# Runtime test for unsorted destinations, with a counting-sort fallback ahead of the visit schedule

A Trainium2 kernel in raw Bass, reviewed for correctness before it was run.

## The reference

~~~python
import numpy as np
import jax
import jax.numpy as jnp
def _softmax(x, axis=-1):
    return jax.nn.softmax(x, axis=axis)
def _gelu(x):
    return jax.nn.gelu(x, approximate=True)
def _silu(x):
    return jax.nn.silu(x)
def _sigmoid(x):
    return jax.nn.sigmoid(x)
def _layernorm(x, axis=-1, eps=1e-05):
    m = jnp.mean(x, axis=axis, keepdims=True)
    v = jnp.var(x, axis=axis, keepdims=True)
    return (x - m) / jnp.sqrt(v + eps)
def _scatter_add(tgt, idx, src, axis=0):
    return tgt.at[idx].add(src)
def _segment_sum(src, seg, n):
    return jax.ops.segment_sum(src, seg, n)
kernel_name = 'mk_gnn_resnorm_d2_gnn_r8_f32ec6'
def setup_inputs(seed: int=0):
    np.random.seed(seed)
    _w = jnp.asarray
    def _rec_inputs():
        import jax
        import jax.numpy as jnp
        _gk = jax.random.key(seed)
        x = -0.0003713 + 1 * jax.random.normal(jax.random.fold_in(_gk, 1), (6250, 256), jnp.float32)
        _s = jax.random.randint(jax.random.fold_in(_gk, 2), (50000,), 0, 6250, jnp.int32)
        _d = jax.random.randint(jax.random.fold_in(_gk, 3), (50000,), 0, 6250, jnp.int32)
        _loop = jnp.arange(6250, dtype=jnp.int32)
        src = jnp.concatenate([_s, _d, _loop])
        dst = jnp.concatenate([_d, _s, _loop])
        _o = jnp.argsort(dst, stable=True)
        src = src[_o]
        dst = dst[_o]
        edge_weight1 = jax.random.uniform(jax.random.fold_in(_gk, 12), (106250, 1), jnp.float32, 0.0, 0.999998)
        return (x, src, dst, edge_weight1)
    x, src, dst, edge_weight1 = _rec_inputs()
    def _L0_gnn_setup():
        import jax, jax.numpy as jnp
        import numpy as np
        N_NODES = 6250
        DIM_H = 256
        N_EDGES = 100000
        LN_EPS = 1e-05
        def _layer_norm(x, g, b):
            mu = jnp.mean(x, axis=-1, keepdims=True)
            var = jnp.mean(jnp.square(x - mu), axis=-1, keepdims=True)
            return (x - mu) * jax.lax.rsqrt(var + LN_EPS) * g + b
        key = jax.random.key(seed)
        ks = jax.random.split(key, 12)
        d = DIM_H
        def lin(k, fan_in, fan_out):
            lim = 1.0 / np.sqrt(fan_in)
            kw, kb = jax.random.split(k)
            W = jax.random.uniform(kw, (fan_in, fan_out), jnp.float32, -lim, lim)
            b = jax.random.uniform(kb, (fan_out,), jnp.float32, -lim, lim)
            return (W, b)
        h = jax.random.normal(ks[0], (N_NODES, d), jnp.float32)
        e = jax.random.randint(ks[1], (2, N_EDGES), 0, N_NODES, jnp.int64)
        d2 = jax.random.uniform(ks[2], (N_EDGES, 1), jnp.float32)
        mW1, mb1 = lin(ks[3], 2 * d + 1, d)
        mW2, mb2 = lin(ks[4], d, d)
        ln_g = jnp.ones((d,), jnp.float32)
        ln_b = jnp.zeros((d,), jnp.float32)
        uW1, ub1 = lin(ks[5], 2 * d, d)
        uW2, ub2 = lin(ks[6], d, d)
        return {'h': h, 'e': e, 'd2': d2, 'mW1': mW1, 'mb1': mb1, 'ln_g': ln_g, 'ln_b': ln_b, 'mW2': mW2, 'mb2': mb2, 'uW1': uW1, 'ub1': ub1, 'uW2': uW2, 'ub2': ub2}
    _L0_gnn_all = _L0_gnn_setup()
    _L0_gnn_in = {k: v for k, v in _L0_gnn_all.items() if k in ('mW1', 'mb1', 'ln_g', 'ln_b', 'mW2', 'mb2', 'uW1', 'ub1', 'uW2', 'ub2')}
    del _L0_gnn_all
    def _L1_gnn_setup():
        import jax, jax.numpy as jnp
        import numpy as np
        DIM = 256
        HIDDEN = 256
        NUM_ENT = 25000
        NUM_TRI = 25000
        NUM_EDGES = 75000
        key = jax.random.key(seed)
        k1, k2, k3, k4, k5 = jax.random.split(key, 5)
        entity_emb = jax.random.normal(k1, (NUM_ENT, DIM), dtype=jnp.float32)
        src_idx = jax.random.randint(k2, (NUM_EDGES,), 0, NUM_ENT, dtype=jnp.int64)
        dst_idx = jax.random.randint(k3, (NUM_EDGES,), 0, NUM_TRI, dtype=jnp.int64)
        entity_triangle_index = jnp.stack([src_idx, dst_idx], axis=0)
        bound = 1.0 / np.sqrt(DIM)
        W = jax.random.uniform(k4, (HIDDEN, DIM), minval=-bound, maxval=bound, dtype=jnp.float32)
        b = jax.random.uniform(k5, (HIDDEN,), minval=-bound, maxval=bound, dtype=jnp.float32)
        return {'entity_emb': entity_emb, 'entity_triangle_index': entity_triangle_index, 'num_triangles': NUM_TRI, 'W': W, 'b': b}
    _L1_gnn_all = _L1_gnn_setup()
    _L1_gnn_in = {k: v for k, v in _L1_gnn_all.items() if k in ('W', 'b')}
    del _L1_gnn_all
    return {'x': x, 'src': src, 'dst': dst, 'edge_weight1': edge_weight1, 'L0_gnn_mW1': _L0_gnn_in['mW1'], 'L0_gnn_mb1': _L0_gnn_in['mb1'], 'L0_gnn_ln_g': _L0_gnn_in['ln_g'], 'L0_gnn_ln_b': _L0_gnn_in['ln_b'], 'L0_gnn_mW2': _L0_gnn_in['mW2'], 'L0_gnn_mb2': _L0_gnn_in['mb2'], 'L0_gnn_uW1': _L0_gnn_in['uW1'], 'L0_gnn_ub1': _L0_gnn_in['ub1'], 'L0_gnn_uW2': _L0_gnn_in['uW2'], 'L0_gnn_ub2': _L0_gnn_in['ub2'], 'L1_gnn_W': _L1_gnn_in['W'], 'L1_gnn_b': _L1_gnn_in['b']}
def reference(x, src, dst, edge_weight1, L0_gnn_mW1, L0_gnn_mb1, L0_gnn_ln_g, L0_gnn_ln_b, L0_gnn_mW2, L0_gnn_mb2, L0_gnn_uW1, L0_gnn_ub1, L0_gnn_uW2, L0_gnn_ub2, L1_gnn_W, L1_gnn_b):
    import jax
    import jax.numpy as jnp
    def _L0_gnn_ref(h, e, d2, mW1, mb1, ln_g, ln_b, mW2, mb2, uW1, ub1, uW2, ub2):
        import jax, jax.numpy as jnp
        import numpy as np
        N_NODES = 6250
        DIM_H = 256
        N_EDGES = 100000
        LN_EPS = 1e-05
        def _layer_norm(x, g, b):
            mu = jnp.mean(x, axis=-1, keepdims=True)
            var = jnp.mean(jnp.square(x - mu), axis=-1, keepdims=True)
            return (x - mu) * jax.lax.rsqrt(var + LN_EPS) * g + b
        ei, ej = (e[0], e[1])
        hi = h[ei]
        hj = h[ej]
        x = jnp.concatenate((hi, hj, d2), axis=-1)
        msg = jax.nn.silu(x @ mW1 + mb1)
        msg = _layer_norm(msg, ln_g, ln_b)
        msg = jax.nn.silu(msg @ mW2 + mb2)
        agg = jax.ops.segment_sum(msg, ei, num_segments=h.shape[0])
        y = jnp.concatenate((h, agg), axis=-1)
        y = jax.nn.silu(y @ uW1 + ub1) @ uW2 + ub2
        return h + y
    def _L1_gnn_ref(entity_emb, entity_triangle_index, num_triangles, W, b):
        import jax, jax.numpy as jnp
        import numpy as np
        DIM = 256
        HIDDEN = 256
        NUM_ENT = 25000
        NUM_TRI = 25000
        NUM_EDGES = 75000
        src_idx = entity_triangle_index[0]
        dst_idx = entity_triangle_index[1]
        msgs = entity_emb[src_idx]
        agg = jax.ops.segment_sum(msgs, dst_idx, num_segments=num_triangles)
        counts = jax.ops.segment_sum(jnp.ones((src_idx.shape[0],), dtype=entity_emb.dtype), dst_idx, num_segments=num_triangles)
        agg = jnp.where(counts[:, None] > 0, agg / jnp.maximum(counts, 1.0)[:, None], agg)
        tri_out = jax.nn.relu(agg @ W.T + b)
        return tri_out
    edge_index = jnp.stack([src, dst])
    x = _layernorm(x + _L0_gnn_ref(x, edge_index, edge_weight1, L0_gnn_mW1, L0_gnn_mb1, L0_gnn_ln_g, L0_gnn_ln_b, L0_gnn_mW2, L0_gnn_mb2, L0_gnn_uW1, L0_gnn_ub1, L0_gnn_uW2, L0_gnn_ub2), axis=-1)
    x = _layernorm(x + _L1_gnn_ref(x, edge_index, 6250, L1_gnn_W, L1_gnn_b), axis=-1)
    return x
_drawn_inputs = setup_inputs
def setup_inputs(seed=0):
    import zlib
    import numpy as np
    out = dict(_drawn_inputs(seed))
    spreads = {'L0_gnn_ln_g': (1.0, 0.2), 'L0_gnn_ln_b': (0.0, 0.1)}
    factors = {'edge_weight1': 43.935, 'L0_gnn_mb1': 3.034, 'L0_gnn_ub1': 8.0, 'L0_gnn_ub2': 3.058}
    for name, (base, spread) in spreads.items():
        noise = np.random.default_rng([zlib.crc32(name.encode()), seed]).standard_normal(out[name].shape)
        drawn = base * np.exp(spread * noise) if base else spread * noise
        out[name] = jnp.asarray(drawn.astype(out[name].dtype))
    for name, factor in factors.items():
        out[name] = (out[name] * factor).astype(out[name].dtype)
    return out
~~~

## The kernel before

This version passed the check below.

Parts that the change does not touch are left out, as marked.

~~~python
import concourse.bass as bass
from concourse import mybir
from contextlib import ExitStack
N = 6250
D = 256
E = 106250
P = 128
H = D // P
LN_EPS = 1e-5
QT = 4
TILES = -(-E // P)
CHUNKS = -(-TILES // P)
FULL = E // P
REST = E - FULL * P
NB = 125
BLOCKS = N // NB
QUADS = -(-(TILES + BLOCKS - 1) // QT)
VISITS = QUADS * QT
ROWS = N + NB
PAD = N
SUMROWS = 50 * P
TABLES = QT
PARTS = 3
CW = D + 1
ROUND = 1.5 * 2.0 ** 23
MAGIC = 0x5F3759DF
NEWTON = 3
NEWTON_OPS = 4 + 3 * NEWTON
assert BLOCKS * NB == N and SUMROWS >= N + P and REST > 0 and NB + PARTS == P and D == 256
def gnn(nc, x, src, dst, edge_w, mW1, mb1, ln_g, ln_b, mW2, mb2, uW1, ub1, uW2, ub2, W, b, out):
    f32, i32, bf16 = mybir.dt.float32, mybir.dt.int32, mybir.dt.bfloat16
    ALU = mybir.AluOpType
    ACT = mybir.ActivationFunctionType
    AX = mybir.AxisListType
    p_tab = nc.dram_tensor("p_tab", (ROWS, D), f32, kind="Internal").ap()
    x1_tab = nc.dram_tensor("x1_tab", (ROWS, D), f32, kind="Internal").ap()
    sums = [nc.dram_tensor(f"sum_{r}", (SUMROWS, D), f32, kind="Internal").ap() for r in range(TABLES)]
    with ExitStack() as ctx:
        def sb(name, shape, dt=f32):
            return ctx.enter_context(nc.sbuf_tensor(name, shape, dt))
        def sem(name):
            return ctx.enter_context(nc.semaphore(name))
        ident = sb("ident", [P, P])
        identh = sb("identh", [P, P], bf16)
        lower = sb("lower", [P, P])
        nextp = sb("nextp", [P, P])
        wrap = sb("wrap", [P, P])
        zeros = sb("zeros", [P, D])
        ones = sb("ones", [P, P], bf16)
        onesf = sb("onesf", [P, P])
        nodes = sb("nodes", [P, NB], bf16)
        w1 = sb("w1", [P, 2 * H, D])
        w2 = sb("w2", [P, H, D])
        u1 = sb("u1", [P, 2 * H, D])
# ... lines 55 to 124 left out
        scr = sb("scr", [P, QT, P])
        idx = sb("idx", [P, 2, QT], i32)
        key = sb("key", [P, 2, QT])
        keyh = sb("keyh", [P, 2, 2, QT], bf16)
        dup = sb("dup", [P, 2, QT])
        dif = sb("dif", [P, 2, QT, 2])
        sidx = sb("sidx", [P, 2, QT], i32)
        bst = sb("bst", [P, 2, QT, 6])
        mom = sb("mom", [P, 2, 5, QT])
        nwt = sb("nwt", [P, 2, 5, QT])
        cnt = sb("cnt", [P, 2, 2])
        mv2 = sb("mv2", [NB, 2, 2])
        bst2 = sb("bst2", [NB, 2, 6])
        tnum_i = sb("tnum_i", [P, CHUNKS], i32)
        viota_i = sb("viota_i", [P, VISITS], i32)
        tnum = sb("tnum", [P, CHUNKS])
        thi = sb("thi", [P, 4, CHUNKS])
        tprev = sb("tprev", [P, CHUNKS])
        first_v = sb("first_v", [P, CHUNKS])
        next_v = sb("next_v", [P, CHUNKS])
        ps = ctx.enter_context(nc.psum_tensor("ps", [P, 7, 512], f32))
        psh = ctx.enter_context(nc.psum_tensor("psh", [P, QT, P], bf16))
        PM, PZ, PP, PK = 0, 2, 4, 6
        def flat(ap):
            return ap.rearrange("p a b -> p (a b)")
        SPLIT = ((0, 112), (112, NB))
        s_const, s_constc, s_zeroed, s_pad = sem("s_const"), sem("s_constc"), sem("s_zeroed"), sem("s_pad")
        s_edges, s_weights, s_tables = sem("s_edges"), sem("s_weights"), sem("s_tables")
        s_ends, s_tile, s_prev, s_range = sem("s_ends"), sem("s_tile"), sem("s_prev"), sem("s_range")
        s_done_g, s_count, s_blk, s_pick, s_picked, s_visit = (sem("s_done_g"), sem("s_count"), sem("s_blk"),
                                                               sem("s_pick"), sem("s_picked"), sem("s_visit"))
        s_bias, s_wpart, s_wrow, s_wtr, s_wt = sem("s_bias"), sem("s_wpart"), sem("s_wrow"), sem("s_wtr"), sem("s_wt")
        s_xload = [sem("s_xload0"), sem("s_xload1")]
        s_xt, s_xtev, s_pqmm, s_prow, s_q1, s_qr, s_q2, s_q3 = (
            sem("s_xt"), sem("s_xtev"), sem("s_pqmm"), sem("s_prow"), sem("s_q1"), sem("s_qr"), sem("s_q2"), sem("s_q3"))
        s_pst = [sem("s_pst0"), sem("s_pst1")]
        s_turn_pool, s_turn_dve, s_turn_act = sem("s_turn_pool"), sem("s_turn_dve"), sem("s_turn_act")
        s_x1st, s_out, s_ones = sem("s_x1st"), sem("s_out"), sem("s_ones")
        EDGE = [["staged", "gat0", "gat1", "hot", "hott", "hev", "keyt", "same", "dup", "dif", "sidx", "qexp", "pre",
                 "keys", "silu", "bst", "mom", "newt", "norm", "ztr", "zev", "mm", "msg", "ded", "tot", "added"],
                ["staged", "gat0", "gat1", "hot", "agg", "acc"]]
        e = [{n: sem(f"e{l}_{n}") for n in EDGE[l]} for l in range(2)]
        BLOCK = ["load0", "load1", "xcopy", "half", "agg", "cnt", "cols", "colev", "hmm", "hpre", "hid", "hcols", "hcolev",
                 "omm", "oadd", "res", "bst", "aggr", "stat", "newt", "norm"]
        k = [{n: sem(f"b{l}_{n}") for n in BLOCK} for l in range(2)]
        block = ctx.enter_context(nc.Block())
        def steps(eng, n, lag, step, ahead=0):
            lo = 4
            hi = (n - ahead) // 2 * 2
            for q in range(-ahead, lo):
                step(q, q % 2)
            with eng.Fori(lo // 2, hi // 2) as it:
                for par in (0, 1):
                    step(it * 2 + par, par)
            for q in range(hi, n + lag):
                step(q, q % 2)
        def live(q, n):
            return not isinstance(q, int) or 0 <= q < n
        def half_count(q):
            return q // 2 + 1
        def later(q, n):
            return not isinstance(q, int) or q >= n
        def inverse_root(dve, v, w, sem_, at, between=()):
            nc.vector.tensor_scalar(w[0], v, LN_EPS, None, ALU.add).then_inc(sem_, 1)
            nc.vector.tensor_scalar(w[1], v, LN_EPS, -0.5, ALU.add, ALU.mult).then_inc(sem_, 1)
            dve.wait_ge(sem_, at + 1)
            nc.vector.tensor_scalar(w[2].bitcast(i32), w[0].bitcast(i32), 1, None, ALU.logical_shift_right)\
                .then_inc(sem_, 1)
            dve.wait_ge(sem_, at + 3)
            nc.vector.tensor_scalar(w[4].bitcast(i32), w[2].bitcast(i32), -1.0, float(MAGIC), ALU.mult, ALU.add)\
                .then_inc(sem_, 1)
            for i in range(NEWTON):
                dve.wait_ge(sem_, at + 4 + 3 * i)
                nc.vector.tensor_tensor(w[2], w[4], w[4], ALU.mult).then_inc(sem_, 1)
                if i < len(between):
                    between[i]()
                dve.wait_ge(sem_, at + 5 + 3 * i)
                nc.vector.tensor_tensor(w[3], w[2], w[1], ALU.mult).then_inc(sem_, 1)
                dve.wait_ge(sem_, at + 6 + 3 * i)
                nc.vector.scalar_tensor_tensor(out=w[4], in0=w[3], scalar=1.5, in1=w[4], op0=ALU.add, op1=ALU.mult)\
                    .then_inc(sem_, 1)
        @block.sync
        def _(sp):
            sp.wait_ge(s_pad, 3)
            last, left = CHUNKS - 1, FULL - (CHUNKS - 1) * P
            for a, arr in enumerate((src, dst, edge_w.rearrange("e o -> (e o)"))):
                dest = loaded[:, a] if a == 2 else loaded[:, a].bitcast(i32)
                sp.dma_start(dest[:, 0:last, :], arr[0:last * P * P].rearrange("(k r e) -> r k e", r=P, e=P))\
                    .then_inc(s_edges, 16)
                sp.dma_start(dest[0:left, last, :], arr[last * P * P:FULL * P].rearrange("(r e) -> r e", e=P))\
                    .then_inc(s_edges, 16)
                sp.dma_start(dest[left:left + 1, last, 0:REST], arr[FULL * P:E].rearrange("(r e) -> r e", e=REST))\
                    .then_inc(s_edges, 16)
            for dest, arr in ((w1, mW1[0:2 * D, :]), (w2, mW2), (u1, uW1), (u2, uW2), (wl, W)):
                sp.dma_start(dest[:, :, :], arr.rearrange("(k p) d -> p k d", p=P)).then_inc(s_weights, 16)
            for dest, row in ((w1cf[:, 0, :], mW1[2 * D:2 * D + 1, :]), (b1b[:, :], mb1), (b2f[:, 0, :], mb2),
                              (ub1b[:, :], ub1), (ub2b[:, :], ub2), (blb[:, :], b)):
                row = row if len(row.shape) == 2 else row.rearrange("(a n) -> a n", a=1)
                sp.dma_start(dest, row.to_broadcast([P, D])).then_inc(s_weights, 16)
            for a, row in enumerate((ln_g, ln_b)):
                for h in range(H):
                    sp.dma_start(gb[:, h, a:a + 1], row[h * P:(h + 1) * P].rearrange("(p a) -> p a", a=1))\
                        .then_inc(s_weights, 16)
            sp.wait_ge(s_zeroed, 1)
            for t in sums:
                sp.dma_start(t.rearrange("(p a) d -> p a d", p=P),
                             zeros[:, :].unsqueeze(1).to_broadcast([P, SUMROWS // P, D])).then_inc(s_tables, 16)
            for t in (p_tab, x1_tab):
                sp.dma_start(t[N:ROWS, :], zeros[0:NB, :]).then_inc(s_tables, 16)
            sp.wait_ge(s_wpart, 5)
            sp.dma_start(big[NB:P, :, :, :].rearrange("p j k d -> p j (k d)"),
                         w1cp[0:PARTS, :, :].rearrange("p k d -> p (k d)").unsqueeze(1)
                         .to_broadcast([PARTS, BLOCKS, PARTS * D])).then_inc(s_wrow, 16)
            def pq_step(q, par):
                if live(q + 1, BLOCKS):
                    o = 1 - par
                    if later(q + 1, 2):
                        sp.wait_ge(s_xt, q)
                    for a, z in SPLIT:
                        sp.dma_start(pxin[a:z, o, :], x[bass.ds((q + 1) * NB + a, z - a), :]).then_inc(s_xload[o], 16)
                if live(q - 1, BLOCKS):
                    o = 1 - par
                    sp.wait_ge(s_prow, q)
                    for a, z in SPLIT:
                        sp.dma_start(p_tab[bass.ds((q - 1) * NB + a, z - a), :], prow[a:z, o, :])\
                            .then_inc(s_pst[o], 16)
            steps(sp, BLOCKS, 1, pq_step, ahead=1)
            sp.wait_ge(e[0]["added"], 16 * QT * QUADS)
            def load_0(q, par):
                if later(q, 2):
                    sp.wait_ge(k[0]["half"], q - 1)
                for r in range(TABLES):
                    for a, z in SPLIT:
                        sp.dma_start(blk[a:z, par, r, :], sums[r][bass.ds(q * NB + a, z - a), :])\
                            .then_inc(k[0][f"load{par}"], 16)
                for a, z in SPLIT:
                    sp.dma_start(rows[a:z, bass.ds(q, 1), 0:D].rearrange("p a d -> p (a d)"),
                                 x[bass.ds(q * NB + a, z - a), :]).then_inc(k[0][f"load{par}"], 16)
            steps(sp, BLOCKS, 0, load_0)
            def store(l, to):
                def step(q, par):
                    sp.wait_ge(k[l]["norm"], q + 1)
                    for a, z in SPLIT:
                        sp.dma_start(to[bass.ds(q * NB + a, z - a), :],
                                     rows[a:z, bass.ds(q, 1), 0:D].rearrange("p a d -> p (a d)"))\
                            .then_inc(s_x1st if l == 0 else s_out, 16)
                return step
            steps(sp, BLOCKS, 0, store(0, x1_tab))
# ... lines 273 to 281 left out
            sp.wait_ge(s_out, 32 * BLOCKS)
        @block.gpsimd
        def _(pool):
            nc.gpsimd.memset(loaded[:, 0:2, CHUNKS - 1, :].bitcast(i32), PAD).then_inc(s_pad, 2)
            nc.gpsimd.memset(loaded[:, 2, CHUNKS - 1, :], 0.0).then_inc(s_pad, 1)
            nc.gpsimd.memset(zeros[:, :], 0.0).then_inc(s_zeroed, 1)
            nc.gpsimd.memset(ident[:, :], 0.0).then_inc(s_constc, 1)
            nc.gpsimd.memset(lower[:, :], 1.0).then_inc(s_constc, 1)
            nc.gpsimd.memset(nextp[:, :], 0.0).then_inc(s_constc, 1)
            nc.gpsimd.memset(wrap[:, :], 0.0).then_inc(s_constc, 1)
            nc.gpsimd.memset(ones[:, :], 1.0).then_inc(s_const, 1)
            nc.gpsimd.memset(onesf[:, :], 1.0).then_inc(s_const, 1)
            nc.gpsimd.iota(trash_i[:, :], pattern=[[0, QT]], base=N, channel_multiplier=1).then_inc(s_constc, 1)
            nc.gpsimd.iota(tnum_i[:, :], pattern=[[P, CHUNKS]], base=0, channel_multiplier=1).then_inc(s_constc, 1)
            nc.gpsimd.iota(viota_i[:, :], pattern=[[1, VISITS]], base=0, channel_multiplier=0).then_inc(s_constc, 1)
            pool.wait_ge(s_constc, 7)
            for mat, op, fill, base in ((ident, ALU.not_equal, 1.0, 0), (lower, ALU.is_gt, 0.0, 0),
                                        (nextp, ALU.not_equal, 1.0, 1)):
                nc.gpsimd.affine_select(out=mat[:, :], in_=mat[:, :], compare_op=op, fill=fill, base=base,
                                        pattern=[[-1, P]], channel_multiplier=1).then_inc(s_const, 1)
            nc.gpsimd.affine_select(out=wrap[:, :], in_=wrap[:, :], compare_op=ALU.not_equal, fill=1.0, base=1 - P,
                                    pattern=[[P, P]], channel_multiplier=1).then_inc(s_const, 1)
            nc.gpsimd.tensor_copy(trash[:, :], trash_i[:, :]).then_inc(s_const, 1)
            nc.gpsimd.tensor_copy(tnum[:, :], tnum_i[:, :]).then_inc(s_const, 1)
            pool.wait_ge(s_const, 8)
            nc.gpsimd.tensor_copy(identh[:, :], ident[:, :]).then_inc(s_const, 1)
            nc.gpsimd.tensor_copy(nodes[:, :], viota_i[:, 0:NB]).then_inc(s_const, 1)
            pool.wait_ge(s_tables, 16 * (TABLES + 2))
            for par in (0, 1):
                pool.wait_ge(s_pst[par], 32 * BLOCKS // 2)
            def gather(l, table, slots):
                def step(q, par):
                    pool.wait_ge(e[l]["staged"], q + 1)
                    if l == 0 and later(q, 2):
                        pool.wait_ge(e[l]["pre"], q - 1)
                    for u in range(QT):
                        if l == 1 and later(q, 2):
                            pool.wait_ge(e[l]["agg"], (q - 2) * QT + u + 1)
                        if u == 0 or (l == 1 and later(q, 2)):
                            pool.sem_inc(s_turn_pool, 1)
                        pool.indirect_dma_start(
                            out=slots[:, par, u, 0:D], out_offset=None, in_=table[:, :],
                            in_offset=bass.IndirectOffsetOnAxis(ap=idx[:, par, u:u + 1], axis=0))\
                            .then_inc(e[l][f"gat{par}"], 16)
                return step
            def add(q, par):
                pool.wait_ge(e[0]["tot"], q + 1)
                pool.wait_ge(e[0]["sidx"], q + 1)
                if later(q, 1):
                    pool.wait_ge(e[0]["added"], q * (16 * QT))
                pool.sem_inc(s_turn_pool, 1)
                for u in range(QT):
                    pool.indirect_dma_start(
                        out=sums[u][:, :], in_=tot[:, par, u, :], in_offset=None,
                        out_offset=bass.IndirectOffsetOnAxis(ap=sidx[:, par, u:u + 1], axis=0),
                        compute_op=ALU.add).then_inc(e[0]["added"], 16)
            gather_0 = gather(0, p_tab, gat)
            def step_0(q, par):
                if live(q + 1, QUADS):
                    gather_0(q + 1, 1 - par)
                if live(q - 2, QUADS):
                    add(q - 2, par)
            steps(pool, QUADS, 2, step_0, ahead=1)
            def copy_x(q, par):
                pool.wait_ge(k[0][f"load{par}"], half_count(q) * (32 * (TABLES + 1)))
                if later(q, 2):
                    pool.wait_ge(k[0]["cols"], q - 1)
                pool.sem_inc(s_turn_pool, 1)
                nc.gpsimd.tensor_copy(xin[0:NB, par, :], rows[0:NB, bass.ds(q, 1), 0:D]
                                      .rearrange("p a d -> p (a d)")).then_inc(k[0]["xcopy"], 1)
            steps(pool, BLOCKS, 0, copy_x)
            pool.wait_ge(s_x1st, 32 * BLOCKS)
            pool.wait_ge(s_tables, 16 * (TABLES + 2))
            steps(pool, QUADS, 0, gather(1, x1_tab, msg))
        @block.tensor
        def _(pe):
            pe.wait_ge(s_const, 10)
            pe.wait_ge(s_weights, 16 * 15)
            for kd in range(H):
                for kh in range(H):
                    last = nc.tensor.transpose(ps[:, PK, (kd * H + kh) * P:(kd * H + kh + 1) * P],
                                               wl[:, kh, kd * P:(kd + 1) * P], ident[:, :])
            last.then_inc(s_wtr, 1)
            pe.wait_ge(s_wt, 1)
            pe.wait_ge(s_tile, 4)
            nc.tensor.matmul(ps[:, PK, 0:CHUNKS], nextp[:, :], thi[:, 3, :], start=True, stop=False)
            nc.tensor.matmul(ps[:, PK, 1:CHUNKS], wrap[:, :], thi[:, 3, 0:CHUNKS - 1], start=False, stop=True)\
                .then_inc(s_prev, 1)
            HV = VISITS // 2
            for c in range(CHUNKS):
                pe.wait_ge(s_done_g, c + 1)
                for v in range(2):
                    last = nc.tensor.matmul(ps[:, v, 0:HV], onesf[:, :], pick[:, c % 2, 0, v * HV:(v + 1) * HV],
                                            start=c == 0, stop=c == CHUNKS - 1)
                last.then_inc(s_count, 1)
            pe.wait_ge(s_blk, 1)
            pe.wait_ge(s_edges, 16 * 9)
            for c in range(CHUNKS):
                pe.wait_ge(s_pick, 2 * (c + 1))
                for a in range(3):
                    edges = ends[:, a, c, :] if a < 2 else loaded[:, 2, c, :]
                    for v in range(2):
                        last = nc.tensor.matmul(ps[:, 2 * a + v, 0:HV], edges, pick[:, c % 2, 0, v * HV:(v + 1) * HV],
                                                start=c == 0, stop=c == CHUNKS - 1)
                last.then_inc(s_picked, 1)
            pe.wait_ge(s_visit, 4)
            def pq_step(q, par):
                if live(q, BLOCKS):
# ... lines 390 to 392 left out
                    for h in range(H):
                        last = nc.tensor.transpose(ps[:, PZ + par, h * P:h * P + NB],
                                                   pxin[:, par, h * P:(h + 1) * P], ident[0:NB, 0:NB])
                    last.then_inc(s_xt, 1)
# ... lines 397 to 527 left out
            def aggregate(q, par):
                pe.wait_ge(e[1]["hot"], q + 1)
                pe.wait_ge(e[1][f"gat{par}"], half_count(q) * (16 * QT))
                for u in range(QT):
                    if later(q, 1):
                        pe.wait_ge(e[1]["acc"], (q - 1) * QT + u + 1)
                    nc.tensor.matmul(ps[0:NB, u, 0:CW], same[:, par, u, 0:NB], msg[:, par, u, 0:CW],
                                     start=True, stop=True).then_inc(e[1]["agg"], 1)
            pe.wait_ge(s_ones, 1)
            steps(pe, QUADS, 0, aggregate)
# ... lines 538 to 561 left out
        def _(ac):
            ac.wait_ge(s_wtr, 1)
            nc.scalar.activation(flat(wt[:, :, :]), ps[:, PK, :], ACT.Copy).then_inc(s_wt, 1)
            def pq_step(q, par):
                if live(q, BLOCKS):
# ... lines 567 to 651 left out
            def block_1(q, par):
# ... lines 653 to 655 left out
                nc.scalar.activation(col[:, par, 0:H, 0:NB],
                                     ps[:, PZ + par, 0:H * P].rearrange("p (h n) -> p h n", n=P)[:, :, 0:NB],
                                     ACT.Copy).then_inc(t["colev"], 1)
            steps(ac, BLOCKS, 0, block_1)
        @block.vector
        def _(dve):
            def split(first, rest, parts, sem_, at):
                left = [first, *rest]
                nc.vector.tensor_copy(parts[0], first).then_inc(sem_, 1)
                for i in range(PARTS - 1):
                    dve.wait_ge(sem_, at + 2 * i + 1)
                    nc.vector.tensor_tensor(left[i + 1], left[i], parts[i], ALU.subtract).then_inc(sem_, 1)
                    dve.wait_ge(sem_, at + 2 * i + 2)
                    nc.vector.tensor_copy(parts[i + 1], left[i + 1]).then_inc(sem_, 1)
            dve.wait_ge(s_edges, 16 * 9)
            nc.vector.tensor_copy(ends[:, :, :, :], loaded[:, 0:2].bitcast(i32)).then_inc(s_ends, 1)
            dve.wait_ge(s_ends, 1)
            dve.wait_ge(s_const, 10)
            nc.vector.tensor_reduce(out=thi[:, 0, :], in_=ends[:, 1], axis=AX.X, op=ALU.min).then_inc(s_tile, 1)
            nc.vector.tensor_reduce(out=thi[:, 1, :], in_=ends[:, 1], axis=AX.X, op=ALU.max).then_inc(s_tile, 1)
            nc.vector.tensor_copy(viota[:, :], viota_i[:, :]).then_inc(s_ends, 1)
            dve.wait_ge(s_tile, 2)
            nc.vector.tensor_scalar(thi[:, 0:2, :], thi[:, 0:2, :], 1.0 / NB, (NB - 1) / (2.0 * NB),
                                    ALU.mult, ALU.subtract).then_inc(s_tile, 1)
            dve.wait_ge(s_tile, 3)
            nc.vector.tensor_scalar(thi[:, 0:2, :], thi[:, 0:2, :], ROUND, None, ALU.add).then_inc(s_ends, 1)
            dve.wait_ge(s_ends, 3)
            nc.vector.tensor_scalar(thi[:, 2:4, :], thi[:, 0:2, :], ROUND, float(BLOCKS - 1), ALU.subtract, ALU.min)\
                .then_inc(s_tile, 1)
            dve.wait_ge(s_tile, 4)
            nc.vector.scalar_tensor_tensor(out=next_v[:, :], in0=thi[:, 3, :], scalar=1.0, in1=tnum[:, :],
                                           op0=ALU.add, op1=ALU.add).then_inc(s_range, 1)
            dve.wait_ge(s_prev, 1)
            nc.vector.tensor_tensor(first_v[:, :], ps[:, PK, 0:CHUNKS], tnum[:, :], ALU.add).then_inc(s_range, 1)
            dve.wait_ge(s_range, 2)
            HV = VISITS // 2
            for c in range(CHUNKS):
                if c >= 2:
                    dve.wait_ge(s_count, c - 1)
                nc.vector.tensor_scalar(pick[:, c % 2, 0, :], viota[:, :], next_v[:, c:c + 1], None, ALU.is_ge)\
                    .then_inc(s_done_g, 1)
            dve.wait_ge(s_count, CHUNKS)
            nc.vector.tensor_tensor(vdst[:, :].rearrange("p (a v) -> p a v", a=2),
                                    viota[:, :].rearrange("p (a v) -> p a v", a=2), ps[:, 0:2, 0:HV], ALU.subtract)\
                .then_inc(s_blk, 1)
            for c in range(CHUNKS):
                if c >= 2:
                    dve.wait_ge(s_picked, c - 1)
                nc.vector.tensor_scalar(pick[:, c % 2, 1, :], viota[:, :], next_v[:, c:c + 1], None, ALU.is_ge)\
                    .then_inc(s_pick, 1)
                dve.wait_ge(s_pick, 2 * c + 1)
                nc.vector.scalar_tensor_tensor(out=pick[:, c % 2, 0, :], in0=viota[:, :], scalar=first_v[:, c:c + 1],
                                               in1=pick[:, c % 2, 1, :], op0=ALU.is_ge, op1=ALU.subtract)\
                    .then_inc(s_pick, 1)
            dve.wait_ge(s_blk, 1)
            nc.vector.tensor_copy(vblk[:, :], vdst[:, :]).then_inc(s_blk, 1)
            dve.wait_ge(s_picked, CHUNKS)
            def picked(a):
                return ps[:, 2 * a:2 * a + 2, 0:HV]
            def halves(ap):
                return ap.rearrange("p (a v) -> p a v", a=2)
            nc.vector.tensor_copy(halves(vsrc[:, :]), picked(0)).then_inc(s_visit, 1)
            nc.vector.tensor_copy(halves(vkey[:, :]), picked(0)).then_inc(s_visit, 1)
            nc.vector.scalar_tensor_tensor(out=halves(vloc[:, :]), in0=halves(vdst[:, :]), scalar=float(-NB),
                                           in1=picked(1), op0=ALU.mult, op1=ALU.add).then_inc(s_visit, 1)
            nc.vector.tensor_copy(halves(wrest[:, 0, :]), picked(2)).then_inc(s_visit, 1)
            dve.wait_ge(s_visit, 4)
            nc.vector.tensor_scalar(pick[:, 0, 0, :], vloc[:, :], 0.0, None, ALU.is_ge).then_inc(s_visit, 1)
            dve.wait_ge(s_visit, 5)
            nc.vector.scalar_tensor_tensor(out=pick[:, 0, 1, :], in0=vloc[:, :], scalar=float(NB), in1=pick[:, 0, 0, :],
                                           op0=ALU.is_lt, op1=ALU.mult).then_inc(s_visit, 1)
            dve.wait_ge(s_visit, 6)
            nc.vector.scalar_tensor_tensor(out=pick[:, 1, 0, :], in0=vkey[:, :], scalar=float(-PAD),
                                           in1=pick[:, 0, 1, :], op0=ALU.add, op1=ALU.mult).then_inc(s_visit, 1)
            dve.wait_ge(s_visit, 7)
            nc.vector.tensor_scalar(vkey[:, :], pick[:, 1, 0, :], float(PAD), None, ALU.add).then_inc(s_visit, 1)
            dve.wait_ge(s_visit, 8)
            nc.vector.tensor_copy(vkeyh[:, 0, :], vkey[:, :]).then_inc(s_visit, 1)
            dve.wait_ge(s_visit, 9)
            nc.vector.tensor_tensor(vkeyh[:, 1, :], vkey[:, :], vkeyh[:, 0, :], ALU.subtract).then_inc(s_visit, 1)
            split(wrest[:, 0, :], [wrest[:, 1, :], viota[:, :]], [vwgt[:, :, i] for i in range(PARTS)], s_visit, 10)
            dve.wait_ge(s_visit, 10 + 2 * PARTS - 1)
# ... lines 738 to 740 left out
            dve.wait_ge(s_bias, 5)
            nc.vector.tensor_scalar(b2f[:, 0, :], b2p[:, 0, :], ident[:, 0:1], None, ALU.mult).then_inc(s_range, 1)
            dve.wait_ge(s_range, 3)
            nc.vector.scalar_tensor_tensor(out=b2f[:, 1, :], in0=b2p[:, 1, :], scalar=ident[:, 1:2], in1=b2f[:, 0, :],
                                           op0=ALU.mult, op1=ALU.add).then_inc(s_range, 1)
            dve.wait_ge(s_range, 4)
            nc.vector.scalar_tensor_tensor(out=b2r[:, :], in0=b2p[:, 2, :], scalar=ident[:, 2:3], in1=b2f[:, 1, :],
                                           op0=ALU.mult, op1=ALU.add).then_inc(s_bias, 1)
            def pq_step(q, par):
                if live(q, BLOCKS):
# ... lines 751 to 757 left out
                    nc.vector.tensor_tensor(qres[:, par, :], ps[0:NB, PM + par, D:2 * D],
                                            big[0:NB, bass.ds(q, 1), 0, :].rearrange("p a d -> p (a d)"),
                                            ALU.subtract).then_inc(s_qr, 1)
                if live(q - 1, BLOCKS):
                    o = 1 - par
                    dve.wait_ge(s_q2, q)
                    nc.vector.tensor_tensor(big[0:NB, bass.ds(q - 1, 1), 2, :].rearrange("p a d -> p (a d)"),
                                            qres[:, o, :], big[0:NB, bass.ds(q - 1, 1), 1, :]
                                            .rearrange("p a d -> p (a d)"), ALU.subtract).then_inc(s_q3, 1)
            steps(dve, BLOCKS, 1, pq_step)
            s = e[0]
            def stage(q, par, l):
                if later(q, 2):
                    dve.wait_ge(e[l][f"gat{par}"], half_count(q - 2) * (16 * QT))
                    dve.sem_inc(s_turn_dve, 1)
                nc.vector.tensor_copy(idx[:, par, :], vsrc[:, bass.ds(q * QT, QT)]).then_inc(e[l]["staged"], 1)
            def stage_keys(q, par):
                if later(q, 2):
# ... lines 776 to 778 left out
                nc.vector.tensor_copy(key[:, par, :], vkey[:, bass.ds(q * QT, QT)])
                nc.vector.tensor_copy(keyh[:, par, :, :], vkeyh[:, :, bass.ds(q * QT, QT)]).then_inc(s["keys"], 1)
            def one_hot(q, par, u):
                if u == 0 and later(q, 2):
# ... lines 783 to 787 left out
                else:
                    nc.vector.tensor_copy(hot[:, par, :, NB:P], vwgt[:, bass.ds(q * QT, QT), :]).then_inc(s["hot"], 1)
            def pre(q, par):
                dve.wait_ge(s[f"gat{par}"], half_count(q) * (16 * QT))
# ... lines 792 to 794 left out
                nc.vector.tensor_tensor(act[:, par, :, :],
                                        ps[:, PP:PP + 2, :].rearrange("p b (u d) -> p (b u) d", u=2),
                                        gat[:, par, :, :], ALU.add).then_inc(s["pre"], 1)
            def norm(q, par):
                dve.wait_ge(s["silu"], q + 1)
# ... lines 800 to 805 left out
                m = mom[:, par]
                nc.vector.tensor_tensor(m[:, 0], bst[:, par, :, 1], bst[:, par, :, 4], ALU.subtract).then_inc(s["mom"], 1)
                nc.vector.tensor_tensor(m[:, 1], bst[:, par, :, 1], bst[:, par, :, 4], ALU.add).then_inc(s["mom"], 1)
                nc.vector.tensor_tensor(m[:, 2], bst[:, par, :, 2], bst[:, par, :, 5], ALU.add).then_inc(s["mom"], 1)
                dve.wait_ge(s["mom"], 6 * q + 1)
                nc.vector.scalar_tensor_tensor(out=m[:, 0], in0=m[:, 0], scalar=0.25, in1=m[:, 0],
                                               op0=ALU.mult, op1=ALU.mult).then_inc(s["mom"], 1)
                if more:
                    one_hot(q + 2, par, 1)
                dve.wait_ge(s["mom"], 6 * q + 4)
                nc.vector.scalar_tensor_tensor(out=m[:, 3], in0=m[:, 2], scalar=1.0 / D, in1=m[:, 0],
                                               op0=ALU.mult, op1=ALU.add).then_inc(s["mom"], 1)
                nc.vector.tensor_scalar(m[:, 4], m[:, 1], 0.5, None, ALU.mult).then_inc(s["mom"], 1)
                if more:
                    one_hot(q + 2, par, 2)
# ... lines 821 to 883 left out
            def result(q, par, l):
                row = rows[0:NB, bass.ds(q, 1), 0:D].rearrange("p a d -> p (a d)")
                dve.wait_ge(t["omm"], q + 1)
                nc.vector.tensor_tensor(hpre2[0:NB, par, :], ps[0:NB, PK, par * D:(par + 1) * D],
                                        (ub2b if l == 0 else blb)[0:NB, :], ALU.add).then_inc(t["oadd"], 1)
                dve.wait_ge(t["oadd"], q + 1)
                if l == 0:
                    dve.wait_ge(t["xcopy"], q + 1)
                    nc.vector.scalar_tensor_tensor(out=row, in0=row, scalar=2.0, in1=hpre2[0:NB, par, :],
                                                   op0=ALU.mult, op1=ALU.add).then_inc(t["res"], 1)
                else:
                    dve.wait_ge(t[f"load{par}"], half_count(q) * 32)
                    nc.vector.scalar_tensor_tensor(out=row, in0=hpre2[0:NB, par, :], scalar=0.0, in1=xin[0:NB, par, :],
                                                   op0=ALU.max, op1=ALU.add).then_inc(t["res"], 1)
                dve.wait_ge(t["res"], q + 1)
                dve.sem_inc(s_turn_dve, 1)
# ... lines 900 to 907 left out
            def normalise_all():
# ... lines 909 to 911 left out
                def normalise(q, par):
                    row = rows[0:NB, bass.ds(q, 1), 0:D].rearrange("p a d -> p (a d)")
                    nc.vector.tensor_scalar(row, row, mst[:, bass.ds(q, 1), 0], nwb[:, 4, bass.ds(q, 1)],
                                            ALU.subtract, ALU.mult).then_inc(t["norm"], 1)
                steps(dve, BLOCKS, 0, normalise)
            t = k[0]
# ... lines 918 to 947 left out
            def accumulate(q, par):
                to = [dve.value_load(vblk[0:1, bass.ds(q * QT + u, 1)], min_val=0, max_val=BLOCKS - 1)
                      for u in range(QT)]
                for u in range(QT):
                    row = rows[0:NB, bass.ds(to[u], 1), 0:CW].rearrange("p a d -> p (a d)")
                    dve.wait_ge(s["agg"], q * QT + u + 1)
                    if u > 0 or later(q, 1):
                        dve.wait_ge(s["acc"], q * QT + u)
                    nc.vector.tensor_tensor(row, ps[0:NB, u, 0:CW], row, ALU.add).then_inc(s["acc"], 1)
            def step_1(q, par):
                if live(q + 1, QUADS):
# ... lines 959 to 965 left out
            def mean(q, par):
                sums_ = rows[0:NB, bass.ds(q, 1), 0:CW].rearrange("p a d -> p (a d)")
                nc.vector.tensor_scalar(cnt[0:NB, par, 0:1], sums_[:, D:CW], 1.0, None, ALU.max).then_inc(t["cnt"], 1)
                dve.wait_ge(t["cnt"], 2 * q + 1)
                nc.vector.reciprocal(cnt[0:NB, par, 1:2], cnt[0:NB, par, 0:1]).then_inc(t["cnt"], 1)
# ... lines 971 to 983 left out
_INS = ["x", "src", "dst", "edge_weight1", "L0_gnn_mW1", "L0_gnn_mb1", "L0_gnn_ln_g", "L0_gnn_ln_b", "L0_gnn_mW2",
        "L0_gnn_mb2", "L0_gnn_uW1", "L0_gnn_ub1", "L0_gnn_uW2", "L0_gnn_ub2", "L1_gnn_W", "L1_gnn_b"]
def kernel(**inputs):
# ... lines 987 to 992 left out
    for name in _INS:
        a = _np.ascontiguousarray(inputs[name])
        arrays[f"in_{name}_dram"] = a
        args.append(nc.dram_tensor(f"in_{name}_dram", a.shape, _mybir.dt.from_np(a.dtype), kind="ExternalInput").ap())
    args.append(nc.dram_tensor("out_0_dram", (N, D), _mybir.dt.float32, kind="ExternalOutput").ap())
# ... lines 998 to 1001 left out
~~~

## The change

The visit schedule assumes that the edges arrive sorted by destination. The change compares each tile's lowest block with the highest block of the tile before it and sums the violations into one flag, which the sync, Pool, PE and DVE programs read and branch on. When the flag is set, a counting sort by node block scatters the (src, dst, weight) records into `rec_tab`. The records are then reloaded and the tile ranges recomputed through the same `find_ranges` helper. Sorted input should skip all of this and run as before.

~~~diff
--- before.py
+++ after.py
@@ -32,8 +32,9 @@
     ALU = mybir.AluOpType
     ACT = mybir.ActivationFunctionType
     AX = mybir.AxisListType
     p_tab = nc.dram_tensor("p_tab", (ROWS, D), f32, kind="Internal").ap()
+    rec_tab = nc.dram_tensor("rec_tab", (CHUNKS * P * P, 3), f32, kind="Internal").ap()
     x1_tab = nc.dram_tensor("x1_tab", (ROWS, D), f32, kind="Internal").ap()
     sums = [nc.dram_tensor(f"sum_{r}", (SUMROWS, D), f32, kind="Internal").ap() for r in range(TABLES)]
     with ExitStack() as ctx:
         def sb(name, shape, dt=f32):
@@ -141,8 +142,20 @@
         thi = sb("thi", [P, 4, CHUNKS])
         tprev = sb("tprev", [P, CHUNKS])
         first_v = sb("first_v", [P, CHUNKS])
         next_v = sb("next_v", [P, CHUNKS])
+        down = sb("down", [P, CHUNKS + 1])
+        down_i = sb("down_i", [P, 1], i32)
+        scratch = big[:, :, :, :].rearrange("p j k d -> p (j k d)").bitcast(f32)
+        W_ALL = CHUNKS * P
+        f_blk, f_mask, f_pos, f_cum0, f_cum1 = (scratch[:, i * W_ALL:(i + 1) * W_ALL] for i in range(5))
+        f_cum = (f_cum0, f_cum1)
+        f_pos_i = scratch[:, 5 * W_ALL:6 * W_ALL].bitcast(i32)
+        f_rec = scratch[:, 6 * W_ALL:9 * W_ALL].rearrange("p (c a) -> p c a", a=3)
+        f_sorted = scratch[:, 9 * W_ALL:12 * W_ALL]
+        f_run = sb("f_run", [P, 2])
+        f_slot_i = sb("f_slot_i", [P, 1], i32)
+        f_slot = sb("f_slot", [P, 3])
         ps = ctx.enter_context(nc.psum_tensor("ps", [P, 7, 512], f32))
         psh = ctx.enter_context(nc.psum_tensor("psh", [P, QT, P], bf16))
         PM, PZ, PP, PK = 0, 2, 4, 6
         def flat(ap):
@@ -158,8 +171,13 @@
         s_xt, s_xtev, s_pqmm, s_prow, s_q1, s_qr, s_q2, s_q3 = (
             sem("s_xt"), sem("s_xtev"), sem("s_pqmm"), sem("s_prow"), sem("s_q1"), sem("s_qr"), sem("s_q2"), sem("s_q3"))
         s_pst = [sem("s_pst0"), sem("s_pst1")]
         s_turn_pool, s_turn_dve, s_turn_act = sem("s_turn_pool"), sem("s_turn_dve"), sem("s_turn_act")
+        s_down, s_flag, f_ends, f_tile, f_prev, f_range = (sem("s_down"), sem("s_flag"), sem("f_ends"), sem("f_tile"),
+                                                           sem("f_prev"), sem("f_range"))
+        f_seq, f_count, f_based, f_ready, f_copied, f_done, f_load, f_back = (
+            sem("f_seq"), sem("f_count"), sem("f_based"), sem("f_ready"), sem("f_copied"), sem("f_done"), sem("f_load"),
+            sem("f_back"))
         s_x1st, s_out, s_ones = sem("s_x1st"), sem("s_out"), sem("s_ones")
         EDGE = [["staged", "gat0", "gat1", "hot", "hott", "hev", "keyt", "same", "dup", "dif", "sidx", "qexp", "pre",
                  "keys", "silu", "bst", "mom", "newt", "norm", "ztr", "zev", "mm", "msg", "ded", "tot", "added"],
                 ["staged", "gat0", "gat1", "hot", "agg", "acc"]]
@@ -202,8 +220,11 @@
                 nc.vector.tensor_tensor(w[3], w[2], w[1], ALU.mult).then_inc(sem_, 1)
                 dve.wait_ge(sem_, at + 6 + 3 * i)
                 nc.vector.scalar_tensor_tensor(out=w[4], in0=w[3], scalar=1.5, in1=w[4], op0=ALU.add, op1=ALU.mult)\
                     .then_inc(sem_, 1)
+        def tiles_down(eng):
+            eng.wait_ge(s_flag, 1)
+            return eng.value_load(down_i[0:1, 0:1], min_val=0, max_val=TILES)
         @block.sync
         def _(sp):
             sp.wait_ge(s_pad, 3)
             last, left = CHUNKS - 1, FULL - (CHUNKS - 1) * P
@@ -230,8 +251,12 @@
                 sp.dma_start(t.rearrange("(p a) d -> p a d", p=P),
                              zeros[:, :].unsqueeze(1).to_broadcast([P, SUMROWS // P, D])).then_inc(s_tables, 16)
             for t in (p_tab, x1_tab):
                 sp.dma_start(t[N:ROWS, :], zeros[0:NB, :]).then_inc(s_tables, 16)
+            with sp.If(tiles_down(sp) > 0):
+                sp.wait_ge(f_done, 16 * W_ALL)
+                sp.dma_start(f_sorted.rearrange("p (k e) -> p k e", k=CHUNKS),
+                             rec_tab.rearrange("(k r e) a -> r k (e a)", r=P, e=P)).then_inc(f_load, 16)
             sp.wait_ge(s_wpart, 5)
             sp.dma_start(big[NB:P, :, :, :].rearrange("p j k d -> p j (k d)"),
                          w1cp[0:PARTS, :, :].rearrange("p k d -> p (k d)").unsqueeze(1)
                          .to_broadcast([PARTS, BLOCKS, PARTS * D])).then_inc(s_wrow, 16)
@@ -305,8 +330,24 @@
             nc.gpsimd.tensor_copy(tnum[:, :], tnum_i[:, :]).then_inc(s_const, 1)
             pool.wait_ge(s_const, 8)
             nc.gpsimd.tensor_copy(identh[:, :], ident[:, :]).then_inc(s_const, 1)
             nc.gpsimd.tensor_copy(nodes[:, :], viota_i[:, 0:NB]).then_inc(s_const, 1)
+            with pool.If(tiles_down(pool) > 0):
+                pool.wait_ge(f_ready, 5)
+                def place(c):
+                    nc.gpsimd.tensor_copy(f_slot_i[:, :], f_pos_i[:, bass.ds(c, 1)]).then_inc(f_copied, 1)
+                    nc.gpsimd.tensor_copy(f_slot[:, :], f_rec[:, bass.ds(c, 1), :].rearrange("p a d -> p (a d)"))\
+                        .then_inc(f_copied, 1)
+                    pool.wait_ge(f_copied, 2 * (c + 1))
+                    pool.sem_inc(s_turn_pool, 1)
+                    pool.indirect_dma_start(
+                        out=rec_tab[:, :], out_offset=bass.IndirectOffsetOnAxis(ap=f_slot_i[:, 0:1], axis=0),
+                        in_=f_slot[:, :], in_offset=None).then_inc(f_done, 16)
+                place(0)
+                with pool.Fori(1, W_ALL) as c:
+                    pool.wait_ge(f_done, 16 * c)
+                    pool.sem_inc(s_turn_pool, 1)
+                    place(c)
             pool.wait_ge(s_tables, 16 * (TABLES + 2))
             for par in (0, 1):
                 pool.wait_ge(s_pst[par], 32 * BLOCKS // 2)
             def gather(l, table, slots):
@@ -362,12 +403,26 @@
                     last = nc.tensor.transpose(ps[:, PK, (kd * H + kh) * P:(kd * H + kh + 1) * P],
                                                wl[:, kh, kd * P:(kd + 1) * P], ident[:, :])
             last.then_inc(s_wtr, 1)
             pe.wait_ge(s_wt, 1)
-            pe.wait_ge(s_tile, 4)
-            nc.tensor.matmul(ps[:, PK, 0:CHUNKS], nextp[:, :], thi[:, 3, :], start=True, stop=False)
-            nc.tensor.matmul(ps[:, PK, 1:CHUNKS], wrap[:, :], thi[:, 3, 0:CHUNKS - 1], start=False, stop=True)\
-                .then_inc(s_prev, 1)
+            def tile_before(tile, prev):
+                pe.wait_ge(tile, 4)
+                nc.tensor.matmul(ps[:, PK, 0:CHUNKS], nextp[:, :], thi[:, 3, :], start=True, stop=False)
+                nc.tensor.matmul(ps[:, PK, 1:CHUNKS], wrap[:, :], thi[:, 3, 0:CHUNKS - 1], start=False, stop=True)\
+                    .then_inc(prev, 1)
+            tile_before(s_tile, s_prev)
+            pe.wait_ge(s_down, 2)
+            nc.tensor.matmul(ps[:, PP, 0:1], onesf[:, :], down[:, CHUNKS:CHUNKS + 1], start=True, stop=True)\
+                .then_inc(s_down, 1)
+            with pe.If(tiles_down(pe) > 0):
+                def counts(q):
+                    pe.wait_ge(f_count, q + 1)
+                    nc.tensor.matmul(ps[:, PZ, 0:1], lower[:, :], f_cum[0][:, W_ALL - 1:W_ALL], start=True, stop=True)
+                    nc.tensor.matmul(ps[:, PZ, 1:2], onesf[:, :], f_cum[0][:, W_ALL - 1:W_ALL], start=True, stop=True)\
+                        .then_inc(f_based, 1)
+                with pe.Fori(0, BLOCKS + 1) as q:
+                    counts(q)
+                tile_before(f_tile, f_prev)
             HV = VISITS // 2
             for c in range(CHUNKS):
                 pe.wait_ge(s_done_g, c + 1)
                 for v in range(2):
@@ -670,25 +725,80 @@
             dve.wait_ge(s_edges, 16 * 9)
             nc.vector.tensor_copy(ends[:, :, :, :], loaded[:, 0:2].bitcast(i32)).then_inc(s_ends, 1)
             dve.wait_ge(s_ends, 1)
             dve.wait_ge(s_const, 10)
-            nc.vector.tensor_reduce(out=thi[:, 0, :], in_=ends[:, 1], axis=AX.X, op=ALU.min).then_inc(s_tile, 1)
-            nc.vector.tensor_reduce(out=thi[:, 1, :], in_=ends[:, 1], axis=AX.X, op=ALU.max).then_inc(s_tile, 1)
+            def find_ranges(sems_, at):
+                ends_, tile, prev, range_ = sems_
+                nc.vector.tensor_reduce(out=thi[:, 0, :], in_=ends[:, 1], axis=AX.X, op=ALU.min).then_inc(tile, 1)
+                nc.vector.tensor_reduce(out=thi[:, 1, :], in_=ends[:, 1], axis=AX.X, op=ALU.max).then_inc(tile, 1)
+                dve.wait_ge(tile, 2)
+                nc.vector.tensor_scalar(thi[:, 0:2, :], thi[:, 0:2, :], 1.0 / NB, (NB - 1) / (2.0 * NB),
+                                        ALU.mult, ALU.subtract).then_inc(tile, 1)
+                dve.wait_ge(tile, 3)
+                nc.vector.tensor_scalar(thi[:, 0:2, :], thi[:, 0:2, :], ROUND, None, ALU.add).then_inc(ends_, 1)
+                dve.wait_ge(ends_, at + 1)
+                nc.vector.tensor_scalar(thi[:, 2:4, :], thi[:, 0:2, :], ROUND, float(BLOCKS - 1), ALU.subtract, ALU.min)\
+                    .then_inc(tile, 1)
+                dve.wait_ge(tile, 4)
+                nc.vector.scalar_tensor_tensor(out=next_v[:, :], in0=thi[:, 3, :], scalar=1.0, in1=tnum[:, :],
+                                               op0=ALU.add, op1=ALU.add).then_inc(range_, 1)
+                dve.wait_ge(prev, 1)
+                nc.vector.tensor_tensor(first_v[:, :], ps[:, PK, 0:CHUNKS], tnum[:, :], ALU.add).then_inc(range_, 1)
+                dve.wait_ge(range_, 2)
             nc.vector.tensor_copy(viota[:, :], viota_i[:, :]).then_inc(s_ends, 1)
-            dve.wait_ge(s_tile, 2)
-            nc.vector.tensor_scalar(thi[:, 0:2, :], thi[:, 0:2, :], 1.0 / NB, (NB - 1) / (2.0 * NB),
-                                    ALU.mult, ALU.subtract).then_inc(s_tile, 1)
-            dve.wait_ge(s_tile, 3)
-            nc.vector.tensor_scalar(thi[:, 0:2, :], thi[:, 0:2, :], ROUND, None, ALU.add).then_inc(s_ends, 1)
-            dve.wait_ge(s_ends, 3)
-            nc.vector.tensor_scalar(thi[:, 2:4, :], thi[:, 0:2, :], ROUND, float(BLOCKS - 1), ALU.subtract, ALU.min)\
-                .then_inc(s_tile, 1)
-            dve.wait_ge(s_tile, 4)
-            nc.vector.scalar_tensor_tensor(out=next_v[:, :], in0=thi[:, 3, :], scalar=1.0, in1=tnum[:, :],
-                                           op0=ALU.add, op1=ALU.add).then_inc(s_range, 1)
-            dve.wait_ge(s_prev, 1)
-            nc.vector.tensor_tensor(first_v[:, :], ps[:, PK, 0:CHUNKS], tnum[:, :], ALU.add).then_inc(s_range, 1)
-            dve.wait_ge(s_range, 2)
+            find_ranges((s_ends, s_tile, s_prev, s_range), 2)
+            nc.vector.tensor_tensor(down[:, 0:CHUNKS], ps[:, PK, 0:CHUNKS], thi[:, 2, :], ALU.is_gt).then_inc(s_down, 1)
+            dve.wait_ge(s_down, 1)
+            nc.vector.tensor_reduce(out=down[:, CHUNKS:CHUNKS + 1], in_=down[:, 0:CHUNKS], axis=AX.X, op=ALU.add)\
+                .then_inc(s_down, 1)
+            dve.wait_ge(s_down, 3)
+            nc.vector.tensor_copy(down_i[:, :], ps[:, PP, 0:1]).then_inc(s_flag, 1)
+            with dve.If(tiles_down(dve) > 0):
+                flat_dst = ends[:, 1].rearrange("p k e -> p (k e)")
+                nc.vector.tensor_scalar(f_blk, flat_dst, 1.0 / NB, (NB - 1) / (2.0 * NB), ALU.mult, ALU.subtract)\
+                    .then_inc(f_back, 1)
+                dve.wait_ge(f_back, 1)
+                nc.vector.tensor_scalar(f_blk, f_blk, ROUND, None, ALU.add).then_inc(f_back, 1)
+                dve.wait_ge(f_back, 2)
+                nc.vector.tensor_scalar(f_blk, f_blk, ROUND, None, ALU.subtract).then_inc(f_back, 1)
+                nc.vector.memset(f_run[:, :], 0.0).then_inc(f_back, 1)
+                nc.vector.memset(f_pos, 0.0).then_inc(f_back, 1)
+                for a, whole in enumerate((ends[:, 0], ends[:, 1], loaded[:, 2])):
+                    nc.vector.tensor_copy(f_rec[:, :, a], whole.rearrange("p k e -> p (k e)")).then_inc(f_ready, 1)
+                dve.wait_ge(f_back, 5)
+                shifts = [1 << i for i in range(W_ALL.bit_length())]
+                assert len(shifts) % 2 == 0 and shifts[-1] < W_ALL
+                SEQ = 1 + 2 * len(shifts) + 5
+                def block_places(q):
+                    n = [0]
+                    def then(instruction):
+                        instruction.then_inc(f_seq, 1)
+                        n[0] += 1
+                        dve.wait_ge(f_seq, q * SEQ + n[0])
+                    then(nc.vector.tensor_scalar(f_mask, f_blk, viota[:, bass.ds(q, 1)], None, ALU.is_equal))
+                    for i, d in enumerate(shifts):
+                        fr, to = f_mask if i == 0 else f_cum[i % 2], f_cum[(i + 1) % 2]
+                        then(nc.vector.tensor_copy(to[:, 0:d], fr[:, 0:d]))
+                        then(nc.vector.tensor_tensor(to[:, d:], fr[:, d:], fr[:, 0:W_ALL - d], ALU.add))
+                    dve.sem_inc(f_count, 1)
+                    dve.wait_ge(f_based, q + 1)
+                    then(nc.vector.scalar_tensor_tensor(out=f_run[:, 1:2], in0=ps[:, PZ, 0:1], scalar=-1.0,
+                                                        in1=f_run[:, 0:1], op0=ALU.add, op1=ALU.add))
+                    then(nc.vector.tensor_tensor(f_run[:, 0:1], ps[:, PZ, 1:2], f_run[:, 0:1], ALU.add))
+                    then(nc.vector.tensor_scalar(f_cum[1], f_cum[0], f_run[:, 1:2], None, ALU.add))
+                    then(nc.vector.tensor_tensor(f_cum[0], f_cum[1], f_mask, ALU.mult))
+                    then(nc.vector.tensor_tensor(f_pos, f_pos, f_cum[0], ALU.add))
+                with dve.Fori(0, BLOCKS + 1) as q:
+                    block_places(q)
+                nc.vector.tensor_copy(f_pos_i, f_pos).then_inc(f_ready, 1)
+                dve.wait_ge(f_ready, 4)
+                dve.sem_inc(f_ready, 1)
+                dve.wait_ge(f_load, 16)
+                for a, whole in enumerate((ends[:, 0], ends[:, 1], loaded[:, 2])):
+                    nc.vector.tensor_copy(whole.rearrange("p k e -> p (k e)"),
+                                          f_sorted.rearrange("p (c a) -> p c a", a=3)[:, :, a]).then_inc(f_ends, 1)
+                dve.wait_ge(f_ends, 3)
+                find_ranges((f_ends, f_tile, f_prev, f_range), 3)
             HV = VISITS // 2
             for c in range(CHUNKS):
                 if c >= 2:
                     dve.wait_ge(s_count, c - 1)
~~~

## The check

The check is the build for the chip, then a run in the instruction-level simulator with its race detector on. The run must end, and the outputs must be finite and agree with the reference within bounds. The ways it can end:

A. it passes
B. a data race: two accesses to the same memory (SBUF, PSUM or DRAM) that nothing orders, a PSUM bank conflict among them
C. a semaphore race: a wait that different increments can meet, or an increment or clear that is not ordered with a wait and can change what the wait sees
D. deadlock or hang: instructions wait on each other for ever, whether the build finds the cycle, the simulator stops, or the run times out
E. NaN or inf turns up in an output or on the way
F. wrong values: finite, but they differ from the reference by more than the check allows
G. a read of memory that was never written or still holds another tile's data, or an access out of bounds
H. the build refuses the kernel: no space, an operand or instruction that the hardware rules do not allow, or a check of the builder such as low-precision accumulation
I. the chip stops the program with an error

## The review, before the run

**Which path runs.** `setup_inputs` sorts by `argsort(dst)`, so the flag should be 0.
- The block number is a monotone function of dst: scale, add `ROUND`, subtract `ROUND`, min 49. So the previous tile's maximum cannot exceed this tile's minimum.
- Tile 0 compares 0 (no `nextp` or `wrap` term reaches it in column 0) with block 0.
- Padding (6250, block 50) is clamped to 49 on both sides, so 49 > 49 is false.
- The matmuls of 0/1 matrices with small integers are exact. `down` is all zero and the four `If` bodies are skipped.

**Flag chain.** `s_down` goes to 1 (DVE compare), 2 (DVE reduce, after `wait_ge(s_down, 1)`), then 3 (PE matmul, after `wait_ge(s_down, 2)`). DVE waits for 3 and writes `down_i`, raising `s_flag`. Each reader runs `eng.wait_ge(s_flag, 1)` before `value_load`, and `down_i` is never written again. No wait can be met by a different increment.

**PSUM.** The compare reads bank PK after `s_prev`. PE does not write again until `s_down` is 2. The sum goes to bank PP, column 0, over all 128 partitions with `start=True`. The later pick matmuls reuse banks 0 to 5, but PE first passes `s_flag`, so DVE's read of PP has finished.

**Uninitialised reads.** `down[:, 0:CHUNKS]` and its last column are both written before use. `onesf` is covered by `pe.wait_ge(s_const, 10)`.

**Refactored ranges.** `s_ends` is 1 from the `ends` copy, 2 from `viota`, 3 from the `ROUND` add. The helper waits for `at + 1` = 3 with `at` = 2. `tile` reaches 4 and `range_` reaches 2, so the later waits on `s_range` 3 and 4 still line up. Moving `viota` earlier is harmless because it follows the `s_const` wait.

**Deadlock.** Sync now waits for `s_flag` before `s_wpart`. All DMAs that DVE and PE need first (`s_edges`, 15 weights) are issued earlier. Pool raises `s_const` to 10 before its branch. ACT has no branch, and only its `s_wt` is needed. No cycle.

**Space.** `W_ALL` = 896, so the fallback uses 12·896 = 10752 fp32 words per partition. `big` holds 50·3·256 bf16 elements, which is 19200 words, so the views fit. The new SBUF tensors total about 60 bytes per partition. The 14 new semaphores bring the visible declarations to 128; the core has 256, of which some are reserved.

**Skipped code, which still has to build.**
- The shift list has 10 entries, so the assert holds and the scan ends in `f_cum[0]`.
- `SEQ` = 26 matches 1 + 20 + 5 calls to `then`. `f_back` reaches 5. `f_ready` reaches 4 and then 5.
- `f_done` reaches 16·896, which the reload waits for. The `rec_tab` view [128, 7, 384] matches `f_sorted`.
- `lower` as lhsT sums the partitions above, which only alters the order inside a block. Positions below 114688 are exact in fp32 and form a permutation.
- Each PZ read finishes before the next `f_count` increment, and `f_slot` is rewritten only after `f_done` reaches 16·c.

Nothing on the main path needs a semaphore raised inside a branch.

**Least trusted place.** The construction deserves the least trust: the bf16-to-fp32 `bitcast` of the flattened `big`, `If` on four engine programs with loops nested inside, and `value_load` on PE, Pool and sync. DVE already uses `value_load`, and all these engines visibly use `Fori` through `steps`, so these forms are likely accepted. Remaining SBUF or semaphore room cannot be confirmed from the omitted lines.

Chances: A 84%, B 3%, C 2%, D 2%, E 1%, F 1%, G 1%, H 5%, I 1%.

Forecast: A

## The result

The version passed the check.

## Which parts matter

Each of these was run through the same check:

- the change without its part at lines 309 to 309 (from `pool.wait_ge(s_tables, 16 * (TABLES + 2))`) of the kernel before: passed the check
- the change without its part at lines 366 to 690 (from `pe.wait_ge(s_tile, 4)`) of the kernel before: deadlocked ("DeadlockException: Deadlock detected! / simulate(): machine quiescent with 28 timeline(s) still parked — deadlock: /   core 0 I-1205: parked on DeviceAcquire { device: Engine { engine: PE, component: WAIT_STAGE }, role: OTHER, parts: DeviceParts { mask: 65535, mode: 0 } }")

## Why

**The flag is zero on this input.** `setup_inputs` sorts the edges by `argsort(dst)`. `find_ranges` maps dst to a block by steps that never reverse order, and clamps low and high alike with `float(BLOCKS - 1)`. The previous tile's high block therefore never exceeds the next tile's low one. Padding compares 49 with 49, and `ALU.is_gt` makes that false.

The run without Pool's branch confirms it. With that part gone, nothing increments `f_done`. A set flag would have held sync for ever at `sp.wait_ge(f_done, 16 * W_ALL)`, which is 14336. That run passed, so sync skipped its body. `is_ge` would have set the flag on sorted input, because 831 tiles share 50 blocks and neighbours often lie in the same one.

**The flag has one producer and every reader waits for it.** `s_down` climbs in a fixed order:
- The compare makes it 1.
- The reduce, after `dve.wait_ge(s_down, 1)`, makes it 2.
- The PE sum, after `pe.wait_ge(s_down, 2)`, makes it 3.

DVE waits for 3 before `nc.vector.tensor_copy(down_i[:, :], ps[:, PP, 0:1]).then_inc(s_flag, 1)`. A wait for 2 there would let DVE read bank PP while the matmul may still be writing it. Each engine passes `eng.wait_ge(s_flag, 1)` before its `value_load`. `down_i` is not written again.

**The run without lines 366 to 690 shows how much hangs on that producer.** The range covers both the PE and the DVE changes, so the only increment of `s_flag` is gone, while the branches of sync and Pool remain.
- In sync's program, `with sp.If(tiles_down(sp) > 0):` stands ahead of `sp.wait_ge(s_wpart, 5)` and of the loads of `pxin` in `pq_step`.
- In Pool's program, the branch stands ahead of the gathers.

Both wait for an increment that no engine makes. PE's transposes read `pxin`, which sync never loads. The tool names an instruction, I-1205, parked on acquiring PE's wait stage. Which line that is cannot be told from what is printed, and lines 390 to 392 are left out, but a stopped PE follows from a stopped sync.

**In the full version there is no cycle.** What DVE and PE need in order to raise `s_flag` comes before the branches: the `s_edges` loads, the weight loads and the constants that take `s_const` to 10. ACT's `s_wt` needs only PE's transposes.

**Counts in the shared helper.** On the main path `s_ends` is 1 after the `ends` copy, 2 after the `viota` copy and 3 after the `ROUND` add. `find_ranges((s_ends, s_tile, s_prev, s_range), 2)` waits for `at + 1`, which is 3. With `at` equal to 1, the first two increments would meet the wait, and `thi` could be read before the add had landed. `s_range` leaves the helper at 2, as before, so the later waits for 3 and 4 still fit.

**PSUM reuse.** DVE's compare reads bank PK after `s_prev`. The count and pick matmuls use banks 0 to 5 only after PE has passed `s_flag`, so DVE's read of PP has ended.

**What is not settled.** The sort itself built, but it was not run. On paper the scan takes ten shifts and ends in `f_cum[0]`. `SEQ` is 26, which matches 1 + 20 + 5 steps. `f_ready` reaches 5. The slots form a permutation of 114688. No run above tests these numbers, the overlay on `big`, or the nested loops on unsorted edges.

## On a chip

The pass covers only the path that skips the branches, so the scatter through `rec_tab`, the reload and the second range search remain open on a chip as they do in the simulator; this rests on the code and on the run without Pool's part. On the path taken, the PSUM hand-overs of the change use increments attached to the matmuls and Vector instructions themselves, which the Trainium skill's page "PSUM — Partial Sum Buffer" gives as the sound form. No run shown here tells how four engines branching on a loaded value behave or what that costs on a chip.

## The review in hindsight

The forecast was right. The deciding step was to settle first which path runs: the review derived a zero flag from the `argsort`, the monotone block number and the padding case "49 > 49 is false". It then checked that "Nothing on the main path needs a semaphore raised inside a branch." The passing run without Pool's branch bears out both statements.

Its chain from `s_down` to `s_flag`, and its remark that sync now waits for `s_flag` before `s_wpart`, name the dependency that deadlocked the run without the PE and DVE parts. It gave the largest share of its remaining doubt to the build, which accepted the forms it had listed.

Its statements about the skipped sort are sound as reading, but beyond the assert and the views, which the build accepted, the pass neither supports nor refutes them. `big` is declared in lines left out, so calling its elements bf16 was an inference. The space count holds for fp32 elements as well, because they would only leave more room.

## What to carry to other kernels

When a change adds a path chosen at run time, work out first which path the checked input takes; then make sure that no wait outside the branch needs an increment made inside it. Every engine that reads the flag must wait for its single producer, and everything the producer needs must be issued ahead of those waits; here, without the producer, the run deadlocked. A pass with the branch skipped shows that the skipped code builds, and nothing about its results, so it needs an input that takes it.
